# A change to a kernel

A Trainium2 kernel in Tile. Each change is traced through the code before it is run; then its result is given, and at the end why.

## The inputs

From the reference program:

~~~python
kernel_name = 'mk_xattn_seq_d2_seqx_r4_39c4d2'
~~~

The reference program's inputs, by name, type and shape:

~~~text
x: float32 [16, 128, 512]
ctx_2048: float32 [16, 128, 512]
L0_xattn_ln1_w: float32 [512]
L0_xattn_ln1_b: float32 [512]
L0_xattn_ln2_w: float32 [512]
L0_xattn_ln2_b: float32 [512]
L0_xattn_maa_x: float32 [512]
L0_xattn_maa_w1: float32 [512, 160]
L0_xattn_maa_w2: float32 [5, 32, 512]
L0_xattn_maa_stack: float32 [1, 5, 512]
L0_xattn_time_decay: float32 [512]
L0_xattn_td_w1: float32 [512, 64]
L0_xattn_td_w2: float32 [64, 512]
L0_xattn_u: float32 [32, 16, 1]
L0_xattn_Wr: float32 [512, 512]
L0_xattn_Wk: float32 [512, 512]
L0_xattn_Wv: float32 [512, 512]
L0_xattn_Wg: float32 [512, 512]
L0_xattn_Wo: float32 [512, 512]
L0_xattn_gn_w: float32 [512]
L0_xattn_gn_b: float32 [512]
L0_xattn_ffn_maa_k: float32 [512]
L0_xattn_ffn_maa_r: float32 [512]
L0_xattn_Wfk: float32 [512, 512]
L0_xattn_Wfr: float32 [512, 512]
L0_xattn_Wfv: float32 [512, 512]
L1_xattn_Wn: float32 [128, 128]
L1_xattn_bn: float32 [128]
L1_xattn_Wm: float32 [128, 128]
L1_xattn_bm: float32 [128]
L1_xattn_Wl: float32 [128, 128]
L1_xattn_bl: float32 [128]
L1_xattn_Wo: float32 [128, 128]
L1_xattn_bo: float32 [128]
~~~

## The kernel

This version passes the check below.

~~~python
from contextlib import ExitStack
import concourse.bass as bass
import concourse.tile as tile
from concourse import mybir
from concourse._compat import with_exitstack
FP = mybir.dt.float32
FPR = mybir.dt.float32r
I32 = mybir.dt.int32
AF = mybir.ActivationFunctionType
ALU = mybir.AluOpType
AX = mybir.AxisListType
B, L, E, H, S = 16, 128, 512, 32, 16
EPS = 1e-5
(V_LN1W, V_LN1B, V_MAAX, V_TD, V_U, V_GNW, V_GNB, V_LN2W, V_LN2B, V_FMK, V_FMR) = range(11)
NV = 11
n = 2
G = B // n
NT = n * L
LEV = (1, 2, 4, 8, 16)
WOFF = {2: 0, 4: 64, 8: 96, 16: 112, 32: 120}
OFF = [0, 1, 2, 3, 4, 4]
ORDER = [3, 4, 2, 1, 0, 5]
DLY = [0.6, 0.2, 0.0, 0.4, 0.8, 0.4]
EARLY = {0: [0, 1], 1: [2, 3, 4], 2: [5, 6, 7]}
LASTX = 2
@with_exitstack
def rwkv_xattn_kernel(ctx: ExitStack, tc: tile.TileContext, a: dict, out: bass.AP):
    nc = tc.nc
    const = ctx.enter_context(tc.tile_pool(name="const", bufs=1))
    small = ctx.enter_context(tc.tile_pool(name="small", bufs=4))
    ps = ctx.enter_context(tc.tile_pool(name="ps", bufs=1, space=bass.MemoryType.PSUM))
    dr = ctx.enter_context(tc.tile_pool(name="dr", bufs=2, space=bass.MemoryType.DRAM))
    sb = ctx.enter_context(tc.tile_pool(name="sb", bufs=2))
    sb1 = ctx.enter_context(tc.tile_pool(name="sb1", bufs=1))
    xpool = ctx.enter_context(tc.tile_pool(name="xp", bufs=3))
    PSB = dict(bx=2, c=2, pt=1, lv=1, ls=1, la=1)
    def T(tag, g=None, last=None):
        if g == G - 1 and last:
            tag = last
        return dict(tag=tag, bufs=PSB[tag])
    def load(name, shape, dt=FP):
        t = const.tile(shape, dt, name=name)
        nc.sync.dma_start(out=t, in_=a[name])
        return t
    def loadx(g):
        x = xpool.tile([128, n, 512], FP, name="x")
        nc.sync.dma_start(out=x, in_=a["x"][n * g : n * g + n].rearrange("b t e -> t b e"))
        return [x[:, b] for b in range(n)]
    x0 = loadx(0)
    ident = load("ident", [128, 128])
    vec = load("vec", [128, NV, 4])
    st = load("st", [128, 2, 4, B])
    w1 = load("maa_w1", [128, 4, 160])
    td1 = load("td_w1", [128, 4, 64])
    td2 = load("td_w2", [128, 512])
    l1w = load("l1w", [128, 4, 128])
    l1b = load("l1b", [128, 4])
    emat = load("emat", [128, 8])
    bdm = load("bdm", [128, 8, 16])
    lvm = load("lvm", [128, 5, 16], I32)
    dgm = load("dgm", [128, 32], I32)
    nc.vector.tensor_scalar(vec[:, V_GNW : V_GNB + 1, :], vec[:, V_GNW : V_GNB + 1, :], 0.5, None, ALU.mult)
    WnT, WmT, Wl, WoT = (l1w[:, i, :] for i in range(4))
    wcT = const.tile([128, 128], FP, name="wcT")
    cb = const.tile([128, 1], FP, name="cb")
    pc = ps.tile([128, 512], FP, name="pc", **T("ls"))
    nc.tensor.matmul(pc[:, 0:128], lhsT=Wl, rhs=WoT, start=True, stop=True)
    nc.tensor.matmul(pc[:, 128:129], lhsT=WoT, rhs=l1b[:, 2:3], start=True, stop=True)
    nc.vector.tensor_copy(wcT, pc[:, 0:128])
    nc.vector.tensor_tensor(cb, pc[:, 128:129], l1b[:, 3:4], ALU.add)
    mhalf = const.tile([128, 1], FP, name="mhalf")
    nc.gpsimd.memset(mhalf, -0.5)
    halft = const.tile([128, 1], FP, name="halft")
    nc.gpsimd.memset(halft, 0.5)
    stk = [const.tile([98, 5, 256], FPR, name=f"sk{i}") for i in range(2)]
    for sk in stk:
        nc.gpsimd.memset(sk[96:98].bitcast(FP), 1.0)
    KX = const.tile([128, 4 * n, 8, 64], FP, name="KX")
    VX = const.tile([128, 4, 4, 128], FP, name="VX")
    AM = const.tile([128, n, 32, 32], FP, name="AM")
    nc.gpsimd.memset(KX.rearrange("p a h s -> p (a h s)"), 0.0)
    nc.gpsimd.memset(VX.rearrange("p c q f -> p (c q f)"), 0.0)
    nc.gpsimd.memset(AM.rearrange("p b h s -> p (b h s)"), 0.0)
    def rownorm(dst, xap, tag, how, ssum=None):
        sm = lambda nm, w=1: small.tile([128, w], FP, name=nm, tag=tag + nm)
        rs, nb = sm("rs"), sm("nb")
        lin = lambda o, i, scale, bias: nc.vector.tensor_scalar(o, i, scale, bias, ALU.mult, ALU.add)
        if how == "dve":
            st6, mv = sm("st6", 6), sm("mv", 2)
            nc.vector.bn_stats(st6, xap)
            nc.vector.bn_aggr(mv, st6)
            lin(nb, mv[:, 0:1], -1.0, 0.0)
            lin(rs, mv[:, 1:2], 1.0, EPS)
        else:
            if ssum is None:
                ssum = sm("su")
                nc.scalar.activation(dst, xap, AF.Identity, accum_out=ssum)
            lin(nb, ssum, -1.0 / E, 0.0)
            sq = sm("sq")
            nc.scalar.activation(dst, xap, AF.Square, bias=nb, accum_out=sq)
            lin(rs, sq, 1.0 / E, EPS)
        nc.gpsimd.tensor_tensor(rs, rs, mhalf[:, 0:1], ALU.pow)
        nc.vector.tensor_tensor(nb, nb, rs, ALU.mult)
        nc.scalar.activation(dst, xap, AF.Identity, bias=nb, scale=rs)
    def axpb(dst, x, vi, y):
        for cc in range(4):
            nc.vector.scalar_tensor_tensor(dst[:, cc], x[:, cc], vec[:, vi, cc : cc + 1], y[:, cc], ALU.mult, ALU.add)
    D = {}
    w2s = const.tile([98, 5, 512], FPR, name="w2s")
    def stack_w2():
        a2 = a["maa_w2"].rearrange("p f e -> p (f e)")
        ws = w2s.rearrange("p f e -> p (f e)")
        for i in range(3):
            c = slice(1024 * i, min(1024 * i + 1024, 2560))
            w2 = sb.tile([128, 1024], FP, name="w2", tag="wb")[:, 0 : c.stop - c.start]
            for r in range(3):
                nc.sync.dma_start(out=w2[32 * r : 32 * r + 32], in_=a2[:, c])
            for r in (0, 64, 32):
                nc.vector.tensor_copy(ws[r : r + 32, c], w2[r : r + 32])
            nc.vector.tensor_tensor(ws[32:64, c], w2[32:64], ws[32:64, c].bitcast(FP), ALU.subtract)
        ms = sb.tile([128, 1024], FP, name="ms", tag="wb")[0:5]
        nc.sync.dma_start(out=ms[:, 0:512], in_=a["maa_stack"].rearrange("p f e -> (p f) e"))
        msh = sb.tile([128, 512], FPR, name="msh", tag="wb")[0:5]
        nc.vector.tensor_copy(msh, ms[:, 0:512])
        msl = sb.tile([128, 512], FPR, name="msl", tag="wc")[0:5]
        nc.vector.tensor_tensor(msl, ms[:, 0:512], msh.bitcast(FP), ALU.subtract)
        msD = dr.tile([2, 5, 512], FP, name="msD", bufs=1)
        nc.sync.dma_start(out=msD[0], in_=msh.bitcast(FP))
        nc.sync.dma_start(out=msD[1], in_=msl.bitcast(FP))
        nc.sync.dma_start(out=w2s[96:98].bitcast(FP), in_=msD)
    wvc = dr.tile([2, 128, 2, 512], FP, name="wvc", bufs=1)
    def center_wv():
        for m2 in range(2):
            wvs = sb.tile([128, 2, 512], FP, name="wvs", tag="wb")
            nc.sync.dma_start(out=wvs, in_=a["Wv"][m2])
            wv = wvs.rearrange("p m (h j) -> p (m h) j", j=16)
            mj = small.tile([128, 64], FP, name="mj", bufs=1)
            nc.vector.tensor_reduce(mj, wv, AX.X, ALU.add)
            nc.vector.tensor_scalar(mj, mj, 1.0 / S, None, ALU.mult)
            nc.vector.tensor_tensor(wv, wv, mj[:, :, None].to_broadcast([128, 64, 16]), ALU.subtract)
            nc.sync.dma_start(out=wvc[m2], in_=wvs)
    def norm_T(xs, sidx, vw, vb, g, xT, how, ssum):
        xn = []
        for b in range(n):
            t = sb.tile([128, 512], FP, name="xn", tag="xn")
            rownorm(t, xs[b], "ln", how, ssum[b])
            xn.append(t)
        nc.gpsimd.tensor_copy(xT[:, :, :, 0], st[:, sidx, :, n * g : n * g + n])
        for c0 in range(0, 4, 2):
            pt = ps.tile([128, 2, n, 128], FP, name="pt", **T("pt"))
            for c in range(2):
                for b in range(n):
                    nc.tensor.transpose(pt[:, c, b], xn[b][:, 128 * (c0 + c) : 128 * (c0 + c) + 128], ident)
            for c in range(2):
                cc = c0 + c
                nc.scalar.activation(xT[:, cc, :, 1:129], pt[:, c], AF.Identity,
                                     bias=vec[:, vb, cc : cc + 1], scale=vec[:, vw, cc : cc + 1])
    def wpair(nm, m2):
        late = nm in ("Wo", "Wfk", "Wfr", "Wfv")
        t = sb.tile([128, 2, 512], FP, name="wb", tag="wc" if late else "wb", bufs=2)
        nc.sync.dma_start(out=t, in_=wvc[m2] if nm == "Wv" else a[nm][m2])
        return t
    def proj(nm, xm, m2):
        pj = ps.tile([128, 2, NT], FP, name="pj", **T("bx"))
        wb = wpair(nm, m2).rearrange("p m (c f) -> p m c f", c=4)
        for m in range(2):
            for cc in range(4):
                nc.tensor.matmul(pj[:, m], lhsT=wb[:, m, cc, :], rhs=xm[:, cc], start=cc == 0, stop=cc == 3)
        return pj.rearrange("p c (b t) -> p c b t", b=n)
    def stageB(g):
        x = x0 if g == 0 else loadx(g)
        D.setdefault(g, {})
        yield
        xaT = sb.tile([128, 4, n, 129], FP, name="xaT")
        norm_T(x, 1, V_LN1W, V_LN1B, g, xaT, "dve", (None, None))
        yield
        sx = sb.tile([128, 4, n, 128], FP, name="sx")
        nc.vector.tensor_tensor(sx, xaT[:, :, :, 0:128], xaT[:, :, :, 1:129], ALU.subtract)
        xq = sb.tile([128, 4, n, 128], FP, name="xq", tag="xm")
        axpb(xq, sx, V_MAAX, xaT[:, :, :, 1:129])
        if g == 0:
            stack_w2()
        p1 = ps.tile([128, 2, NT], FP, name="p1", **T("bx"))
        for k, f in enumerate((128, 32)):
            for cc in range(4):
                nc.tensor.matmul(p1[0:f, k], lhsT=w1[:, cc, 128 * k : 128 * k + f], rhs=xq[:, cc], start=cc == 0,
                                 stop=cc == 3)
        thh = sb.tile([128, 2, NT], FPR, name="thh", tag="wb")
        th = sb.tile([128, 2, NT], FP, name="th", tag="xn")
        thl = sb.tile([128, 2, NT], FPR, name="thl", tag="wb")
        thD = dr.tile([2, 160, NT], FP, name="thD")
        for k, f in enumerate((128, 32)):
            nc.scalar.activation(th[0:f, k], p1[0:f, k], AF.Tanh)
            nc.scalar.copy(thh[0:f, k], th[0:f, k])
            nc.vector.tensor_tensor(thl[0:f, k], th[0:f, k], thh[0:f, k].bitcast(FP), ALU.subtract)
        for v, t in enumerate((thh, thl)):
            for k, f in enumerate((128, 32)):
                nc.sync.dma_start(out=thD[v, 128 * k : 128 * k + f], in_=t[0:f, k].bitcast(FP))
        sk = stk[g % 2]
        for q in range(3):
            nc.sync.dma_start(out=sk[32 * q : 32 * q + 32].bitcast(FP),
                              in_=thD[q // 2].rearrange("(f p) t -> p f t", p=32))
        D[g].update(xaT=xaT, sx=sx)
        if g == 0:
            center_wv()
        yield
    JORD = [0, 3, 1, 2, 4]
    def stageB2(g):
        d = D[g]
        xaT, sx, sk = d["xaT"], d["sx"], stk[g % 2]
        mixed = {}
        def mix(j):
            t = mixed.pop(j) if j in mixed else mix_(j)
            i = JORD.index(j)
            if i < 4:
                mixed[JORD[i + 1]] = mix_(JORD[i + 1])
            return t
        def mix_(j):
            xm = sb.tile([128, 4, n, 128], FP, name="xm", tag="xm")
            for c2 in range(2):
                px = ps.tile([128, 2, NT], FP, name="px", **T("bx"))
                for c in range(2):
                    cc = 2 * c2 + c
                    nc.tensor.matmul(px[:, c], lhsT=w2s[:, j, 128 * cc : 128 * cc + 128], rhs=sk[:, j],
                                     start=True, stop=True)
                sl = slice(2 * c2, 2 * c2 + 2)
                nc.vector.tensor_tensor(xm[:, sl], px.rearrange("p c (b t) -> p c b t", b=n), sx[:, sl], ALU.mult)
                nc.vector.tensor_tensor(xm[:, sl], xm[:, sl], xaT[:, sl, :, 1:129], ALU.add)
            return xm
        def do_w():
            xm = mix(1)
            pd = ps.tile([128, L], FP, name="pd", **T("bx"))
            for cc in range(4):
                for b in range(n):
                    nc.tensor.matmul(pd[64 * b : 64 * b + 64], lhsT=td1[:, cc, :], rhs=xm[:, cc, b], start=cc == 0,
                                     stop=cc == 3)
            dt = sb1.tile([128, L], FP, name="dt")
            nc.scalar.activation(dt, pd, AF.Tanh)
            w = sb1.tile([128, 4, n, 128], FP, name="w")
            pw = [ps.tile([128, 4, L], FP, name="pw", **T("bx")) for _ in range(n)]
            for m in range(4):
                for b in range(n):
                    f = slice(64 * b, 64 * b + 64)
                    nc.tensor.matmul(pw[b][:, m], lhsT=td2[f, 128 * m : 128 * m + 128], rhs=dt[f], start=True, stop=True)
            for m in range(4):
                for b in range(n):
                    nc.scalar.activation(w[:, m, b], pw[b][:, m], AF.Exp, bias=vec[:, V_TD, m : m + 1])
            nc.scalar.activation(w, w, AF.Exp, scale=-1.0)
            d["w"] = w
        def chan(nm, j, name):
            xm = mix(j)
            t = sb.tile([128, 4, n, 128], FP, name=name)
            for m2 in range(2):
                nc.scalar.copy(t[:, 2 * m2 : 2 * m2 + 2], proj(nm, xm, m2))
            d[name] = t
        def do_v():
            xm = mix(2)
            wbs = [wpair("Wv", m2) for m2 in range(2)]
            vt = sb.tile([128, n, 512], FP, name="vt")
            for b in range(n):
                pv = ps.tile([128, 512], FP, name="pv", **T("bx"))
                for m in range(4):
                    nc.tensor.matmul(pv, lhsT=xm[:, m, b], rhs=wbs[m // 2][:, m % 2], start=m == 0, stop=m == 3)
                nc.scalar.copy(vt[:, b], pv)
            d["vt"] = vt
        def do_g():
            xm = mix(4)
            gt = sb1.tile([128, 4, n, 128], FP, name="gt", tag="gt")
            for m2 in range(2):
                pj4 = proj("Wg", xm, m2)
                sl = slice(2 * m2, 2 * m2 + 2)
                nc.scalar.activation(gt[:, sl], pj4, AF.Tanh, scale=0.5)
                nc.vector.scalar_tensor_tensor(gt[:, sl], gt[:, sl], 1.0, pj4, ALU.add, ALU.mult)
            gD = dr.tile([128, 4, n, 128], FP, name="gD", bufs=4)
            nc.sync.dma_start(out=gD, in_=gt)
            d["gD"] = gD
        for j in JORD:
            (lambda: chan("Wk", 0, "k"), do_w, do_v, lambda: chan("Wr", 3, "r"), do_g)[j]()
            yield
    def stageR(g):
        d = D[g]
        k, r, w, vt = d["k"], d["r"], d["w"], d["vt"]
        wl = sb1.tile([128, 4 * n, 124], FP, name="wl")
        src = w.rearrange("p c b t -> p (c b) t")
        for m in LEV:
            v = src.rearrange("p a (k s) -> p a k s", s=2)
            dst = wl[:, :, WOFF[2 * m] : WOFF[2 * m] + 64 // m]
            nc.vector.tensor_tensor(dst, v[:, :, :, 0], v[:, :, :, 1], ALU.mult)
            src = dst
        kf, rf = (t.rearrange("p c b t -> p (c b) t") for t in (k, r))
        s0 = sb1.tile([128, n, 4, 16], FP, name="s0")
        nc.sync.dma_start(out=s0.rearrange("p b c j -> p (b c j)"), in_=a["s0"][g])
        sm = small.tile([128, n, 4], FP, name="sm")
        nc.vector.tensor_reduce(sm, s0, AX.X, ALU.add)
        nc.vector.tensor_scalar(sm, sm, 1.0 / S, None, ALU.mult)
        nc.vector.tensor_tensor(s0, s0, sm[:, :, :, None].to_broadcast([128, n, 4, 16]), ALU.subtract)
        P = sb1.tile([128, 4, n, 128], FP, name="P", tag="at")
        for cc in range(4):
            nc.vector.scalar_tensor_tensor(P[:, cc], r[:, cc], vec[:, V_U, cc : cc + 1], k[:, cc], ALU.mult, ALU.mult)
        def expand(li):
            m = LEV[li]
            ks = sb1.tile([128, 4 * n, 64], FP, name="ks", tag="sq")
            nc.scalar.copy(ks.rearrange("p a (q m) -> p a q m", m=m),
                           kf.rearrange("p a (q s m) -> p a q s m", s=2, m=m)[:, :, :, 0])
            for h in range(8):
                p = slice(16 * h, 16 * h + 16)
                nc.sync.dma_start(out=KX[p, :, h], in_=ks[p])
        def wblock(m, half):
            if m == 1:
                return w.rearrange("p c b (q s) -> p (c b) q s", s=2)[:, :, :, half : half + 1]
            v = wl[:, :, WOFF[m] : WOFF[m] + 128 // m].rearrange("p a (q s) -> p a q s", s=2)[:, :, :, half : half + 1]
            return v if m == 1 else v.to_broadcast([128, 4 * n, 64 // m, m])
        def decay(t, m, half):
            v = t.rearrange("p a (q s m) -> p a q s m", s=2, m=m)[:, :, :, half]
            nc.vector.tensor_tensor(v, v, wblock(m, 1 - half), ALU.mult)
        expand(0)
        decay(kf, 1, 0)
        pd = ps.tile([128, n, 32], FP, name="pdg", **T("lv"))
        for b in range(n):
            for cc in range(4):
                nc.tensor.matmul(pd[:, b, 8 * cc : 8 * cc + 8], lhsT=P[:, cc, b], rhs=emat, start=True, stop=True)
        yield
        for b in range(n):
            nc.vector.copy_predicated(AM[:, b], dgm[:, None, :].to_broadcast([128, 32, 32]),
                                      pd[:, b, :, None].to_broadcast([128, 32, 32]))
        yield
        for li, m in enumerate(LEV):
            pl = []
            for b in range(n):
                t = ps.tile([128, 512], FP, name="pl", **T("lv"))
                for cc in range(4):
                    for c in range(4):
                        cs = slice(32 * c, 32 * c + 32)
                        nc.tensor.matmul(t[cs, 128 * cc : 128 * cc + 128], lhsT=r[:, cc, b, cs],
                                         rhs=KX[:, n * cc + b, :, 16 * c : 16 * c + 16], start=True, stop=True)
                nc.vector.copy_predicated(
                    AM[:, b].rearrange("p h (q s m) -> p h q s m", s=2, m=m)[:, :, :, 0],
                    lvm[:, li].rearrange("p (q m) -> p q m", m=m)[:, None].to_broadcast([128, 32, 16 // m, m]),
                    t.rearrange("p (h q m) -> p h q m", h=32, m=m))
                yield
            decay(rf, m, 1)
            if li < 4:
                expand(li + 1)
                decay(kf, 2 * m, 0)
            yield
        y = sb1.tile([128, n, 512], FP, name="y")
        var = small.tile([128, n, 32], FP, name="var", bufs=2)
        for b in range(n):
            for c in range(4):
                for q in range(4):
                    nc.sync.dma_start(out=VX[32 * q : 32 * q + 32, c, q], in_=vt[32 * c : 32 * c + 32, b, 128 * q : 128 * q + 128])
            pk = ps.tile([128, 512], FP, name="pk", **T("pt"))
            for cc in range(4):
                nc.tensor.transpose(pk[:, 128 * cc : 128 * cc + 128], k[:, cc, b], ident)
            kt = sb1.tile([128, 512], FP, name="kt")
            nc.scalar.copy(kt, pk)
            Sx = sb1.tile([128, 4, 4, 8, 16], FP, name="Sx")
            Sc = s0[:, b, :, None, :].to_broadcast([128, 4, 4, 16])
            def spread(c, src):
                o = Sx[:, c].rearrange("p m (a q) j -> p m a (q j)", a=2)
                nc.vector.tensor_tensor(o, src, bdm.rearrange("p (a q) j -> p a (q j)", a=2)[:, None].to_broadcast([128, 4, 2, 64]), ALU.mult)
            nc.vector.tensor_tensor(Sx[:, 0], s0[:, b, :, None, :].to_broadcast([128, 4, 8, 16]),
                                    bdm[:, None].to_broadcast([128, 4, 8, 16]), ALU.mult)
            vb = vt[:, b].rearrange("p (q x j) -> p x q j", q=4, x=8)
            yield
            for c in range(3):
                cs = slice(32 * c, 32 * c + 32)
                pu = ps.tile([128, 4, 4, 16], FP, name="pu", **T("lv"))
                for cc in range(4):
                    for hf in range(2):
                        f = slice(64 * hf, 64 * hf + 64)
                        nc.tensor.matmul(pu[f, cc], lhsT=kt[cs, 128 * cc + 64 * hf : 128 * cc + 64 * hf + 64],
                                         rhs=vb[cs, 2 * cc + hf], start=True, stop=True)
                wc = wl.rearrange("p (c b) s -> p c b s", b=n)[:, :, b, WOFF[32] + c]
                Sn = sb.tile([128, 4, 4, 16], FP, name="Sn")
                nc.vector.tensor_tensor(Sn, Sc, wc[:, :, None, None].to_broadcast([128, 4, 4, 16]), ALU.mult)
                nc.vector.tensor_tensor(Sn, Sn, pu, ALU.add)
                spread(c + 1, Sn.rearrange("p m q j -> p m (q j)")[:, :, None].to_broadcast([128, 4, 2, 64]))
                Sc = Sn
                yield
            at = sb1.tile([128, 8, 128], FP, name="at")
            for x4 in range(2):
                pa = ps.tile([128, 4, 128], FP, name="pa", **T("pt"))
                for x in range(4):
                    nc.tensor.transpose(pa[:, x], AM[:, b, 4 * (4 * x4 + x) : 4 * (4 * x4 + x) + 4].rearrange("p h s -> p (h s)"), ident)
                nc.scalar.copy(at[:, 4 * x4 : 4 * x4 + 4], pa)
            yield
            po = ps.tile([128, 512], FP, name="po", **T("lv"))
            for cc in range(4):
                for c in range(4):
                    cs = slice(32 * c, 32 * c + 32)
                    nc.tensor.matmul(po[cs, 128 * cc : 128 * cc + 128], lhsT=r[:, cc, b, cs],
                                     rhs=Sx[:, c, cc].rearrange("p h j -> p (h j)"), start=True, stop=True)
                for x in (2 * cc, 2 * cc + 1):
                    for c in range(4):
                        cs = slice(32 * c, 32 * c + 32)
                        nc.tensor.matmul(po[cs, 64 * x : 64 * x + 64], lhsT=at[:, x, cs],
                                         rhs=VX[:, c, :, 16 * x : 16 * x + 16], start=False, stop=True,
                                         skip_group_check=True)
            yield
            nc.scalar.copy(y[:, b], po)
            sq = sb1.tile([128, 512], FP, name="sq")
            nc.scalar.activation(sq, y[:, b], AF.Square)
            nc.vector.tensor_reduce(var[:, b], sq.rearrange("p (h j) -> p h j", j=16), AX.X, ALU.add)
            yield
        v, t, rs = (small.tile([128, n, 32], FP, name=q, bufs=2) for q in ("gv", "gt", "gr"))
        nc.vector.tensor_scalar(v, var, 1.0 / S, EPS, ALU.mult, ALU.add)
        nc.vector.tensor_scalar(t.bitcast(I32), v.bitcast(I32), 1, None, ALU.logical_shift_right)
        nc.vector.tensor_scalar(rs.bitcast(I32), t.bitcast(I32), -1, 0x5F3759DF, ALU.mult, ALU.add)
        for _ in range(4):
            nc.vector.tensor_tensor(t, rs, rs, ALU.mult)
            nc.vector.scalar_tensor_tensor(t, t, -0.5, v, ALU.mult, ALU.mult)
            nc.vector.scalar_tensor_tensor(rs, t, 1.5, rs, ALU.add, ALU.mult)
        y4 = y.rearrange("p b (h j) -> p (b h) j", j=16)
        nc.vector.tensor_tensor(y4, y4, rs.rearrange("p b h -> p (b h)")[:, :, None].to_broadcast([128, n * 32, 16]), ALU.mult)
        d["y"] = y
        yield
    def stageC(g):
        d = D[g]
        x = d["x"] = loadx(g)
        d["ssum"] = [None, None]
        yT = sb1.tile([128, 4, n, 128], FP, name="yT")
        gt = sb1.tile([128, 4, n, 128], FP, name="gt2", tag="xk2")
        nc.sync.dma_start(out=gt, in_=d["gD"])
        for b in range(n):
            pt = ps.tile([128, 4, 128], FP, name="py", **T("pt"))
            for m in range(4):
                nc.tensor.transpose(pt[:, m], d["y"][:, b, 128 * m : 128 * m + 128], ident)
            for m in range(4):
                nc.scalar.activation(yT[:, m, b], pt[:, m], AF.Identity, bias=vec[:, V_GNB, m : m + 1],
                                     scale=vec[:, V_GNW, m : m + 1])
        nc.vector.tensor_tensor(yT, yT, gt, ALU.mult)
        xcT = sb1.tile([128, 4, n, 129], FP, name="xcT")
        sx2 = sb1.tile([128, 4, n, 128], FP, name="sx2")
        xk2 = sb1.tile([128, 4, n, 128], FP, name="xk2")
        def tokmajor(wname, act, use):
            wbs = [wpair(wname, m2) for m2 in range(2)]
            for b in range(n):
                pt = ps.tile([128, 512], FP, name="ptk", **T("c"))
                for m in range(4):
                    nc.tensor.matmul(pt, lhsT=act[:, m, b], rhs=wbs[m // 2][:, m % 2], start=m == 0, stop=m == 3)
                use(b, pt)
        def add(b, y, nm):
            su = small.tile([128, 1], FP, name=nm)
            nc.vector.scalar_tensor_tensor(x[b], y, 1.0, x[b], ALU.mult, ALU.add, accum_out=su)
            return su
        ssum = [None, None]
        def use_o(b, p):
            ssum[b] = add(b, p, "su2")
        tokmajor("Wo", yT, use_o)
        yield
        norm_T(x, 0, V_LN2W, V_LN2B, g, xcT, "act", ssum)
        xc = xcT[:, :, :, 1:129]
        nc.vector.tensor_tensor(sx2, xcT[:, :, :, 0:128], xc, ALU.subtract)
        axpb(xk2, sx2, V_FMK, xc)
        axpb(sx2, sx2, V_FMR, xc)
        yield
        kk = sb1.tile([128, 4, n, 128], FP, name="kk", tag="yT")
        for m2 in range(2):
            pj = ps.tile([128, 2, NT], FP, name="pj", **T("c"))
            wb = wpair("Wfk", m2).rearrange("p m (c f) -> p m c f", c=4)
            for m in range(2):
                for cc in range(4):
                    nc.tensor.matmul(pj[:, m], lhsT=wb[:, m, cc, :], rhs=xk2[:, cc], start=cc == 0, stop=cc == 3)
            q = kk[:, 2 * m2 : 2 * m2 + 2]
            nc.scalar.activation(q, pj.rearrange("p c (b t) -> p c b t", b=n), AF.Relu)
            nc.scalar.activation(q, q, AF.Square)
        yield
        def use_r(b, p):
            t = sx2[:, :, b]
            nc.scalar.activation(t, p.rearrange("p (c t) -> p c t", c=4), AF.Tanh, scale=0.5)
            nc.scalar.activation(t, t, AF.Identity, scale=0.5, bias=halft)
        tokmajor("Wfr", sx2, use_r)
        yield
        def use_f(b, p):
            r = sx2[:, :, b]
            nc.vector.tensor_tensor(r, r, p.rearrange("p (c t) -> p c t", c=4), ALU.mult)
            xv = x[b].rearrange("p (c t) -> p c t", c=4)
            su = small.tile([128, 1], FP, name="su3")
            nc.vector.scalar_tensor_tensor(xv, r, 1.0, xv, ALU.mult, ALU.add, accum_out=su)
            d["ssum"][b] = su
        tokmajor("Wfv", kk, use_f)
        yield
    def inorm(xap, tag, how, ssum=None, tile_=dict(tag="l1n", bufs=1)):
        xn = sb.tile([128, 512], FP, name="l1n", **tile_)
        rownorm(xn, xap, tag, how, ssum)
        return xn
    def context(g, b):
        i = b % 2
        xs = sb1.tile([128, 512], FP, name="xs", tag=("yT", "xk2")[i])
        nc.sync.dma_start(out=xs, in_=a["ctx"][n * g + b])
        xsn = inorm(xs, "xs", "dve", None, dict(tag="e", bufs=2))
        mv = sb1.tile([128, 1024], FP, name="MVe", tag=("xcT", "sx2")[i])
        pm = ps.tile([128, 512], FP, name="pm", **T("ls"))
        nc.tensor.matmul(pm, lhsT=WmT, rhs=xsn, start=True, stop=True)
        nc.scalar.activation(mv[:, 0:512], pm, AF.Identity, bias=l1b[:, 1:2])
        pV = ps.tile([128, 512], FP, name="pV", **T("la"))
        for sc in range(4):
            sl = slice(128 * sc, 128 * sc + 128)
            nc.tensor.matmul(pV[:, sl], lhsT=xs[:, sl], rhs=wcT, start=True, stop=True)
        nc.scalar.copy(mv[:, 512:1024], pV)
        mvD = dr.tile([128, 1024], FP, name="mvD", bufs=16)
        nc.sync.dma_start(out=mvD, in_=mv)
        D.setdefault(g, {}).setdefault("mvD", []).append(mvD)
    def stageE(gs):
        for g in gs:
            for b in range(n):
                context(g, b)
                yield
    def stageX(g):
        d = D[g]
        d["MV"] = []
        for b in range(n):
            if g == G - 1:
                mv = sb.tile([128, 1024], FP, name="MVl", tag="xm")
            else:
                mv = sb.tile([128, 1024], FP, name="MV")
            nc.sync.dma_start(out=mv, in_=d["mvD"][b])
            d["MV"].append(mv)
            yield
    def stageLb(g, b):
        d = D[g]
        xb = d["x"][b]
        mv = d["MV"][b]
        Mm, Vc = mv[:, 0:512], mv[:, 512:1024].rearrange("p (c t) -> p c t", c=4)
        xh = inorm(xb, "xh", "act", d["ssum"][b])
        pn = ps.tile([128, 512], FP, name="pn", **T("ls", g, ("pt", "bx")[b]))
        nc.tensor.matmul(pn, lhsT=WnT, rhs=xh, start=True, stop=True)
        Mn = sb.tile([128, 512], FP, name="Mn")
        nc.scalar.activation(Mn, pn, AF.Identity, bias=l1b[:, 0:1])
        for tt in range(4):
            tsl = slice(128 * tt, 128 * tt + 128)
            pS = ps.tile([128, 512], FP, name="pS", **T("ls", g, ("c", "lv")[b]))
            nc.tensor.matmul(pS, lhsT=Mn[:, tsl], rhs=Mm, start=True, stop=True)
            nm = small.tile([128, 3], FP, name="nm")
            nc.vector.tensor_reduce(nm[:, 0:1], pS, AX.X, ALU.max, negate=True)
            e = sb.tile([128, 512], FP, name="e")
            nc.scalar.activation(e, pS, AF.Exp, bias=nm[:, 0:1], accum_out=nm[:, 1:2])
            nc.vector.reciprocal(nm[:, 2:3], nm[:, 1:2])
            nc.scalar.activation(e, e, AF.Identity, scale=nm[:, 2:3])
            pA = ps.tile([128, 4, 128], FP, name="pA", **T("la", g, ("ls", "la")[b]))
            for sc in range(4):
                nc.tensor.transpose(pA[:, sc], e[:, 128 * sc : 128 * sc + 128], ident)
            AT = sb1.tile([128, 4, 128], FP, name="AT")
            nc.scalar.copy(AT, pA)
            pO = ps.tile([128, 128], FP, name="pO", **T("la", g, ("pt", "bx")[b]))
            for sc in range(4):
                nc.tensor.matmul(pO, lhsT=Vc[:, sc], rhs=AT[:, sc], start=sc == 0, stop=sc == 3)
            nc.vector.scalar_tensor_tensor(xb[:, tsl], pO, cb, xb[:, tsl], ALU.add, ALU.add)
            yield
        nc.sync.dma_start(out=out[n * g + b], in_=xb)
        yield
    def stageL(g):
        gens = [stageLb(g, b) for b in range(n)]
        while gens:
            for q in list(gens):
                try:
                    next(q)
                except StopIteration:
                    gens.remove(q)
            yield
    def interleave(streams):
        live = [[0, cnt, gen, dl, key] for gen, cnt, dl, key in streams]
        while live:
            live.sort(key=lambda s: s[3] + s[0] / s[1])
            s = next(s for s in live if all((q, s[4][1]) in done for q in NEED[s[4][0]]))
            try:
                next(s[2])
                s[0] += 1
            except StopIteration:
                live.remove(s)
                done.add(s[4])
    ST = [(stageB, 3), (stageB2, 5), (stageR, 30), (stageC, 5), (stageL, 6), (stageX, 2)]
    NEED = [(), (0,), (1,), (2,), (3, 5), (), ()]
    done = set()
    def step_of(k, g):
        if k == 5 and g == G - 1:
            return g + LASTX
        return g + OFF[k]
    for step in range(G + max(OFF)):
        streams = []
        for k in ORDER:
            for g in range(G):
                if step_of(k, g) == step:
                    streams.append((ST[k][0](g), ST[k][1], DLY[k], (k, g)))
        if step in EARLY:
            gs = EARLY[step]
            streams.append((stageE(gs), 2 * len(gs), 1, (6, step)))
        interleave(streams)
def _prep(np, inp):
    f = lambda nm: np.asarray(inp[nm])
    def rows(w):
        return w.reshape(4, 128, -1).transpose(1, 0, 2)
    def pairs(w):
        return w.reshape(2, 2, 128, 512).transpose(0, 2, 1, 3)
    def blocks(w):
        return pairs(w.reshape(4, 128, 4, 128).transpose(2, 1, 0, 3).reshape(4, 128, 512))
    L0 = lambda nm: f("L0_xattn_" + nm)
    L1 = lambda nm: f("L1_xattn_" + nm)
    r = {}
    r["x"] = f("x")
    ctx = f("ctx_2048")
    r["ctx"] = ctx
    for nm in ("Wk", "Wr", "Wg", "Wfk"):
        r[nm] = blocks(L0(nm).T)
    r["Wv"] = pairs(L0("Wv").T.reshape(512, 8, 4, 16).transpose(0, 2, 1, 3).reshape(512, 512))
    for nm in ("Wo", "Wfr", "Wfv"):
        r[nm] = pairs(L0(nm).T)
    r["maa_w1"] = rows(L0("maa_w1"))
    r["td_w1"] = rows(L0("td_w1"))
    r["td_w2"] = np.concatenate([L0("td_w2")] * 2)
    r["maa_w2"] = L0("maa_w2").transpose(1, 0, 2)
    r["maa_stack"] = L0("maa_stack").reshape(1, 5, 512)
    vs = [L0("ln1_w"), L0("ln1_b"), L0("maa_x"), L0("time_decay"), L0("u").reshape(512), L0("gn_w"),
          L0("gn_b"), L0("ln2_w"), L0("ln2_b"), L0("ffn_maa_k"), L0("ffn_maa_r")]
    r["vec"] = np.stack(vs).reshape(NV, 4, 128).transpose(2, 0, 1)
    r["st"] = ctx[:, 0:2].reshape(B, 2, 4, 128).transpose(3, 1, 2, 0)
    s0 = ctx[:, 2:18].reshape(G, n, 4, 8, 16, 16)
    r["s0"] = s0.transpose(0, 3, 4, 1, 2, 5).reshape(G, 128, n * 64)
    r["l1w"] = np.stack([L1("Wn").T, L1("Wm").T, L1("Wl"), L1("Wo").T], axis=1)
    r["l1b"] = np.stack([L1("bn"), L1("bm"), L1("bl"), L1("bo")], axis=1)
    r["ident"] = np.eye(128, dtype=np.float32)
    p = np.arange(128)
    r["emat"] = (p[:, None] // 16 == np.arange(8)).astype(np.float32)
    r["bdm"] = np.repeat(r["emat"][:, :, None], 16, 2)
    t = p % 32
    q = np.arange(16)
    lv = []
    for m in LEV:
        s = q // m * 2 * m + q % m
        lv.append((t[:, None] // (2 * m) == s // (2 * m)) & (t[:, None] % (2 * m) >= m))
    r["lvm"] = np.stack(lv, 1).astype(np.int32)
    r["dgm"] = (t[:, None] == np.arange(32)).astype(np.int32)
    return {k: np.ascontiguousarray(v) for k, v in r.items()}
def kernel(**inputs):
    import numpy as _np
    import concourse.bacc as _bacc
    import concourse.tile as _tile
    from concourse import mybir as _mybir
    from concourse.bass_utils import run_bass_kernel_spmd as _run
    nc = _bacc.Bacc("TRN2", target_bir_lowering=False, num_devices=1, dynamic_dma_scratch_size=1024)
    arrays, args = {}, {}
    for name, v in _prep(_np, inputs).items():
        arrays[f"in_{name}_dram"] = v
        args[name] = nc.dram_tensor(f"in_{name}_dram", v.shape, _mybir.dt.from_np(v.dtype), kind="ExternalInput").ap()
    o = nc.dram_tensor("out_0_dram", (B, L, E), FP, kind="ExternalOutput").ap()
    with _tile.TileContext(nc, schedule_with_timeline_sim=True) as tc:
        rwkv_xattn_kernel(tc, args, o)
    r = _run(nc, [arrays], core_ids=[0])
    return r.results[0]["out_0_dram"]
~~~

## The check

Each version is built for the chip and then run in the instruction-level simulator with its race detector on. The run must end, and the outputs must be finite and agree with the reference within bounds. A version can fail by a data race, a semaphore race, a deadlock, NaN or inf, wrong values, a read of memory that it has not written, or a refusal by the build. The simulator fills memory that was never written with NaN and refuses most reads of bytes that still belong to an earlier tile. Tile gives a tile its slot at its first write; tiles of one tag take their slots in the order in which the code first writes them, while other ready work may be reordered; a deadlock over slots is found when the kernel is built.

## Change 1, to the kernel above

~~~diff
--- before.py
+++ after.py
@@ -16,7 +16,8 @@
 n = 2
 G = B // n
 NT = n * L
-LEV = (1, 2, 4, 8, 16)
+PRO = (1, 2, 4, 8, 16)
+LEV = (4, 8, 16)
 WOFF = {2: 0, 4: 64, 8: 96, 16: 112, 32: 120}
 OFF = [0, 1, 2, 3, 4, 4]
 ORDER = [3, 4, 2, 1, 0, 5]
@@ -32,7 +33,7 @@
     dr = ctx.enter_context(tc.tile_pool(name="dr", bufs=2, space=bass.MemoryType.DRAM))
     sb = ctx.enter_context(tc.tile_pool(name="sb", bufs=2))
     sb1 = ctx.enter_context(tc.tile_pool(name="sb1", bufs=1))
-    xpool = ctx.enter_context(tc.tile_pool(name="xp", bufs=3))
+    xpool = ctx.enter_context(tc.tile_pool(name="xp", bufs=2))
     PSB = dict(bx=2, c=2, pt=1, lv=1, ls=1, la=1)
     def T(tag, g=None, last=None):
         if g == G - 1 and last:
@@ -46,7 +47,12 @@
         x = xpool.tile([128, n, 512], FP, name="x")
         nc.sync.dma_start(out=x, in_=a["x"][n * g : n * g + n].rearrange("b t e -> t b e"))
         return [x[:, b] for b in range(n)]
-    x0 = loadx(0)
+    def loadxn(g):
+        t = [sb.tile([128, 512], FP, name="xn") for _ in range(n)]
+        for b in range(n):
+            nc.sync.dma_start(out=t[b], in_=a["x"][n * g + b])
+        return t
+    x0 = loadxn(0)
     ident = load("ident", [128, 128])
     vec = load("vec", [128, NV, 4])
     st = load("st", [128, 2, 4, B])
@@ -55,9 +61,9 @@
     td2 = load("td_w2", [128, 512])
     l1w = load("l1w", [128, 4, 128])
     l1b = load("l1b", [128, 4])
-    emat = load("emat", [128, 8])
+    emat = load("emat", [128, 32])
     bdm = load("bdm", [128, 8, 16])
-    lvm = load("lvm", [128, 5, 16], I32)
+    lvm = load("lvm", [128, 3, 16], I32)
     dgm = load("dgm", [128, 32], I32)
     nc.vector.tensor_scalar(vec[:, V_GNW : V_GNB + 1, :], vec[:, V_GNW : V_GNB + 1, :], 0.5, None, ALU.mult)
     WnT, WmT, Wl, WoT = (l1w[:, i, :] for i in range(4))
@@ -78,6 +84,8 @@
     KX = const.tile([128, 4 * n, 8, 64], FP, name="KX")
     VX = const.tile([128, 4, 4, 128], FP, name="VX")
     AM = const.tile([128, n, 32, 32], FP, name="AM")
+    PP = const.tile([128, 4, 516], FP, name="PP")
+    nc.gpsimd.memset(PP.rearrange("p a f -> p (a f)"), 0.0)
     nc.gpsimd.memset(KX.rearrange("p a h s -> p (a h s)"), 0.0)
     nc.gpsimd.memset(VX.rearrange("p c q f -> p (c q f)"), 0.0)
     nc.gpsimd.memset(AM.rearrange("p b h s -> p (b h s)"), 0.0)
@@ -142,7 +150,7 @@
     def norm_T(xs, sidx, vw, vb, g, xT, how, ssum):
         xn = []
         for b in range(n):
-            t = sb.tile([128, 512], FP, name="xn", tag="xn")
+            t = xs[b] if how == "dve" else sb.tile([128, 512], FP, name="xn")
             rownorm(t, xs[b], "ln", how, ssum[b])
             xn.append(t)
         nc.gpsimd.tensor_copy(xT[:, :, :, 0], st[:, sidx, :, n * g : n * g + n])
@@ -168,7 +176,7 @@
                 nc.tensor.matmul(pj[:, m], lhsT=wb[:, m, cc, :], rhs=xm[:, cc], start=cc == 0, stop=cc == 3)
         return pj.rearrange("p c (b t) -> p c b t", b=n)
     def stageB(g):
-        x = x0 if g == 0 else loadx(g)
+        x = x0 if g == 0 else loadxn(g)
         D.setdefault(g, {})
         yield
         xaT = sb.tile([128, 4, n, 129], FP, name="xaT")
@@ -282,7 +290,7 @@
         k, r, w, vt = d["k"], d["r"], d["w"], d["vt"]
         wl = sb1.tile([128, 4 * n, 124], FP, name="wl")
         src = w.rearrange("p c b t -> p (c b) t")
-        for m in LEV:
+        for m in PRO:
             v = src.rearrange("p a (k s) -> p a k s", s=2)
             dst = wl[:, :, WOFF[2 * m] : WOFF[2 * m] + 64 // m]
             nc.vector.tensor_tensor(dst, v[:, :, :, 0], v[:, :, :, 1], ALU.mult)
@@ -294,9 +302,33 @@
         nc.vector.tensor_reduce(sm, s0, AX.X, ALU.add)
         nc.vector.tensor_scalar(sm, sm, 1.0 / S, None, ALU.mult)
         nc.vector.tensor_tensor(s0, s0, sm[:, :, :, None].to_broadcast([128, n, 4, 16]), ALU.subtract)
-        P = sb1.tile([128, 4, n, 128], FP, name="P", tag="at")
+        dg = PP.rearrange("p a (s q) -> p a s q", s=4)
+        four = lambda t, b, o, k: t[:, :, b].rearrange("p a (q s) -> p a s q", s=4)[:, :, o : o + k]
+        ru = sb1.tile([128, 4, n, 128], FP, name="ru", tag="at")
         for cc in range(4):
-            nc.vector.scalar_tensor_tensor(P[:, cc], r[:, cc], vec[:, V_U, cc : cc + 1], k[:, cc], ALU.mult, ALU.mult)
+            nc.scalar.activation(ru[:, cc], r[:, cc], AF.Identity, scale=vec[:, V_U, cc : cc + 1])
+        def pairs(b):
+            tt = lambda o, x, y: nc.vector.tensor_tensor(o, x, y, ALU.mult)
+            tt(dg[:, :, :, 0:128:4], four(ru, b, 0, 4), four(k, b, 0, 4))
+            tt(dg[:, :, 0:3, 1:129:4], four(r, b, 1, 3), four(k, b, 0, 3))
+            kw = sb1.tile([128, 4, 2, 32], FP, name="kw")
+            tt(kw, four(k, b, 0, 2), four(w, b, 1, 2))
+            tt(dg[:, :, 0:2, 2:129:4], four(r, b, 2, 2), kw)
+            tt(kw[:, :, 0], kw[:, :, 0], w[:, :, b, 2:128:4])
+            tt(dg[:, :, 0, 3:129:4], r[:, :, b, 3:128:4], kw[:, :, 0])
+            pq = ps.tile([128, 512], FP, name="pq", **T("lv"))
+            for cc in range(4):
+                nc.tensor.matmul(pq[32 * cc : 32 * cc + 32], lhsT=emat, rhs=PP[:, cc, 0:512], start=True, stop=True)
+            pc = sb1.tile([128, 512], FP, name="pc4", tag="kt")
+            nc.scalar.copy(pc, pq)
+            p4 = ps.tile([128, 4, 4, 32], FP, name="p4", **T("pt"))
+            for q in range(4):
+                nc.tensor.transpose(p4[:, q].rearrange("p c h -> p (c h)"), pc[:, 128 * q : 128 * q + 128], ident)
+            for cc in range(4):
+                nc.vector.copy_predicated(
+                    AM[:, b, 8 * cc : 8 * cc + 8].rearrange("p h (q s) -> p h q s", s=4),
+                    dgm.rearrange("p (q s) -> p q s", s=4)[:, None].to_broadcast([128, 8, 8, 4]),
+                    p4[:, :, cc, 0:8].rearrange("p s h -> p h s")[:, :, None].to_broadcast([128, 8, 8, 4]))
         def expand(li):
             m = LEV[li]
             ks = sb1.tile([128, 4 * n, 64], FP, name="ks", tag="sq")
@@ -313,16 +345,15 @@
         def decay(t, m, half):
             v = t.rearrange("p a (q s m) -> p a q s m", s=2, m=m)[:, :, :, half]
             nc.vector.tensor_tensor(v, v, wblock(m, 1 - half), ALU.mult)
+        for b in range(n):
+            pairs(b)
+            yield
+        decay(kf, 1, 0)
+        decay(kf, 2, 0)
         expand(0)
-        decay(kf, 1, 0)
-        pd = ps.tile([128, n, 32], FP, name="pdg", **T("lv"))
-        for b in range(n):
-            for cc in range(4):
-                nc.tensor.matmul(pd[:, b, 8 * cc : 8 * cc + 8], lhsT=P[:, cc, b], rhs=emat, start=True, stop=True)
-        yield
-        for b in range(n):
-            nc.vector.copy_predicated(AM[:, b], dgm[:, None, :].to_broadcast([128, 32, 32]),
-                                      pd[:, b, :, None].to_broadcast([128, 32, 32]))
+        decay(kf, 4, 0)
+        decay(rf, 1, 1)
+        decay(rf, 2, 1)
         yield
         for li, m in enumerate(LEV):
             pl = []
@@ -339,7 +370,7 @@
                     t.rearrange("p (h q m) -> p h q m", h=32, m=m))
                 yield
             decay(rf, m, 1)
-            if li < 4:
+            if li < 2:
                 expand(li + 1)
                 decay(kf, 2 * m, 0)
             yield
@@ -621,8 +652,8 @@
     r["l1b"] = np.stack([L1("bn"), L1("bm"), L1("bl"), L1("bo")], axis=1)
     r["ident"] = np.eye(128, dtype=np.float32)
     p = np.arange(128)
-    r["emat"] = (p[:, None] // 16 == np.arange(8)).astype(np.float32)
-    r["bdm"] = np.repeat(r["emat"][:, :, None], 16, 2)
+    r["emat"] = (p[:, None] // 16 == np.arange(32)).astype(np.float32)
+    r["bdm"] = np.repeat(r["emat"][:, 0:8, None], 16, 2)
     t = p % 32
     q = np.arange(16)
     lv = []
@@ -630,7 +661,7 @@
         s = q // m * 2 * m + q % m
         lv.append((t[:, None] // (2 * m) == s // (2 * m)) & (t[:, None] % (2 * m) >= m))
     r["lvm"] = np.stack(lv, 1).astype(np.int32)
-    r["dgm"] = (t[:, None] == np.arange(32)).astype(np.int32)
+    r["dgm"] = (t[:, None] // 4 == np.arange(32) // 4).astype(np.int32)
     return {k: np.ascontiguousarray(v) for k, v in r.items()}
 def kernel(**inputs):
     import numpy as _np
~~~

### Trace

1. The diff, hunk by hunk.
   - `PRO` takes the five decay levels; `LEV` shrinks to (4, 8, 16).
   - Pool `xp` goes from 3 to 2 buffers.
   - `loadxn` puts stageB's x into two `sb` tiles named `xn`; `x0` and stageB use it.
   - `emat` becomes [128, 32], `lvm` [128, 3, 16], `dgm` a 4x4 block mask.
   - Constant `PP` [128, 4, 516] is added and zeroed on GpSimd.
   - `norm_T` works in place for `"dve"`; for `"act"` it still takes `xn` tiles.
   - stageR gets `ru` (tag `at`), `kw`, `pq` (PSUM `lv`), `pc4` (tag `kt`), `p4` (PSUM `pt`) and `pairs`; two levels leave the loop, with new decays and yields.
   - `_prep` follows the new masks.

2. Do the `PP` indices give the right pairs? `dg` splits 516 into 4 x 129. Key s at lag d is at 129s + d + 4q = 128s + (4q + s + d), so block s holds time 4q+s+d. The largest is 3·129 + 124 = 511, inside `PP[:, cc, 0:512]`. Slices `1:129:4`, `2:129:4` and `3:129:4` have 32 elements each, as `four` gives. Lag 2 uses k[s]·w[s+1]·r[s+2]; lag 3 uses k[0]·w[1]·w[2]·r[3]. Unwritten cells are the memset's zeros. The indices agree.

3. Are the new PSUM operands legal? The `pq` matmuls have K=128, 32 output partitions at 0, 32, 64, 96 and 512 columns, one 2 KiB bank. Each starts its own group in its own quadrant, and the Trainium skill's PSUM page places has_written clearing per bank and quadrant. `pc` copies all 128 partitions, all written. The `p4` transposes turn partition 32cc+h into column 32cc+h and block s into time rows. `p4[:, :, cc, 0:8]` selects real heads, and `dgm` selects s//4 == t//4. No GpSimd instruction touches PSUM. This closes.

4. Is the decay state right when level 4 begins? Previously `expand` for m=4 ran after kf decays 1 and 2, with 4 following, and rf had decays 1 and 2. The new lines run `decay(kf, 1, 0)`, `decay(kf, 2, 0)`, `expand(0)`, `decay(kf, 4, 0)`, then rf 1 and 2. Both `pairs` calls read k and r before any of these. The last trip has li=2, m=16, and no expand. Levels 1 and 2 live inside 4x4 blocks, covered by `dgm`. Values agree.

5. Does SBUF hold it? Per partition: constants about 71,884 B, including PP 8,256. `sb` is 2·44,064 + 2,048 = 90,176. `sb1` is 53,152, including kw 1,024. `xp` is 8,192. `small`, at 32 B minimum slots, is 2,048 + 256 + 2,048 = 4,352. Rounding of small constants adds about 100. The sum is about 227,856. With 224 KiB less the 1,024 scratch given in the call, the room is about 228,200. About 300 B remain, so this closes narrowly.

6. Do two `xp` buffers suffice? Only stageC now calls `loadx`. In step g+3, stageC(g) fills one while stageL(g-1) uses the other; stageL(g-2) ended in step g+2. Two are enough.

7. Which tag do the new `xn` tiles use? `load` creates many live bufs=1 constants all assigned to variable `t`, separated only by `name=name`, so an explicit name supplies the tag. Thus `loadxn`, the `"act"` tiles and `th` (`tag="xn"`) share two slots of 2 KiB. In stageB, `loadxn(g)` writes both by DMA before the first `yield`; the transposes in `norm_T` free them only after the next resume.

8. Can stageC's `norm_T` fall between those two resumes? At step 3 the live streams are C(0), R(1), B2(2), B(3); C(0)'s need, R(0), is already done. The key is `s[3] + s[0] / s[1]`. C has delay 0.4, count 5: 0.4, then 0.4 + 0.2. B has delay 0.6, count 3: 0.6, then 0.933. In doubles 0.4 + 0.2 is 0.6000000000000001, above 0.6. So the order is C first part, B(3)'s `loadxn(3)`, C(0)'s `norm_T`, then B(3)'s `norm_T`. Even though C precedes B in `ORDER`, stable sorting does not help, since the keys differ.

9. What do the slots do then? First writes in tag `xn` go in code order: B(3) x[0], B(3) x[1], then C(0) xn[0], xn[1]. Earlier tiles, such as B(2)'s `th`, have finite readers and free their slots. C(0)'s first write of `xn`, the Square activation with `accum_out=sq`, needs B(3)'s x[0] to be released.

10. Could B(3)'s release happen ahead of C(0), since ready work may be reordered? The `bn_stats` and `bn_aggr` of B(3)'s in-place rownorm can. Its last readers are `nc.tensor.transpose(pt[:, c, b], xn[b]...)` into tag `pt`, with `pt=1`. First writes in `pt` also follow code order, and C(0)'s `norm_T` pt tile comes before B(3)'s. C(0)'s pt is first written by a transpose of C(0)'s xn[0]. The chain closes: C xn waits for the slot of B x; B x waits for B's transpose; that waits its turn and slot behind C's pt; C's pt waits for C xn.

11. Did the earlier form avoid this? Its `loadx(g)` put B's data in `xp`, and B's `xn` tiles were written and transposed within one `norm_T`, with no stream between. The split over a yield is new. Steps 0 to 2 contain no stageC, so the first meeting is at step 3, and it does not depend on timing.

12. Weighing: arithmetic, masks, PSUM placement and space close in steps 2 to 6. The cycle of steps 8 to 10 over tags `xn` and `pt` is certain on every schedule that keeps first-write order, and is met when the kernel is built. The forecast is a deadlock over slots found by the build.

Verdict before the run: it deadlocks (chance of passing: 8 in 100).

### Result

The version deadlocked.

~~~text
DeadlockException: Deadlock detected!
Tile x_3999 (needed by I-4000, InstDMACopy from kernel.py::48) is waiting for a slot of tag 'x' (without tag= or offset=, a tile's tag is its name) of pool 'xp' (bufs=2); all of that tag's slots are held by x_1991, x_2894.
Tile MV_4044 (needed by I-4045, InstDMACopy from kernel.py::549) is waiting for a slot of tag 'MV' (without tag= or offset=, a tile's tag is its name) of pool 'sb' (bufs=2); all of that tag's slots are held by MV_2939, MV_3340.
Tile xcT_2918 (needed by I-3070, InstTensorCopy from kernel.py::156) is waiting for a slot of tag 'xcT' (without tag= or offset=, a tile's tag is its name) of pool 'sb1' (bufs=1); all of that tag's slots are held by xcT_2015.
Tile wl_2573 (needed by I-2574, InstTensorTensor from kernel.py::296) is waiting for a slot of tag 'wl' (without tag= or offset=, a tile's tag is its name) of pool 'sb1' (bufs=1); all of that tag's slots are held by wl_1670.
Tile xn_2145 (needed by I-2150, InstActivation from kernel.py::108) is waiting for a slot of tag 'xn' (without tag= or offset=, a tile's tag is its name) of pool 'sb' (bufs=2); all of that tag's slots are held by xn_2141, xn_2142.
Tile wb_2473 (needed by I-2474, InstDMACopy from kernel.py::169) is waiting for a slot of tag 'wc' of pool 'sb' (bufs=2); all of that tag's slots are held by wb_2387, wb_2400.
Tile xaT_4447 (needed by I-4470, InstTensorCopy from kernel.py::156) is waiting for a slot of tag 'xaT' (without tag= or offset=, a tile's tag is its name) of pool 'sb' (bufs=2); all of that tag's slots are held by xaT_2435, xaT_3342.
Tile s0_3684 (needed by I-3685, InstDMACopy from kernel.py::300) is waiting for a slot of tag 's0' (without tag= or offset=, a tile's tag is its name) of pool 'sb1' (bufs=1); all of that tag's slots are held by s0_2579.
[cut]
~~~

## Trying a fix

Steps 8 to 10 found it: xn_2145, the first `xn` tile of C(0), waits at line 108 while xn_2141 and xn_2142, the tiles from `loadxn(3)`, hold both slots across the `yield`. The load must follow that `yield`; the cut message's other waits likely follow.

~~~diff
--- before.py
+++ after.py
@@ -177,7 +177,7 @@
         return pj.rearrange("p c (b t) -> p c b t", b=n)
     def stageB(g):
+        D.setdefault(g, {})
+        yield
         x = x0 if g == 0 else loadxn(g)
-        D.setdefault(g, {})
-        yield
         xaT = sb.tile([128, 4, n, 129], FP, name="xaT")
         norm_T(x, 1, V_LN1W, V_LN1B, g, xaT, "dve", (None, None))
~~~

Loads, in-place norms and transposes of B now stand in one segment, so C's `xn` and `pt` tiles come wholly before or after B's. `x0` stays outside, but no stageC runs until step 3. The tile `th` also lives within one segment. Yield counts, slots and space are unchanged. `ru` crosses a yield, yet only stageR uses tag `at`. The remaining risk is a value or race fault in `pairs` that the deadlock hid. Chance of passing: 86 in 100.

The patched version passed the check.

The run confirms that the deadlock is gone and that `pairs` and the narrow space pass with it, though the patched version was not run on a chip. The patch cures the fault. It gives up having the load of x one part ahead of `norm_T` for every g but 0. "The load must follow that `yield`" is too strong: dropping that `yield` would also put load and transposes in one part.

## Why change 1 failed

The rule is the stated one, first writes of a tag in code order, joined with the interleave keys in the code. Before the change, `stageB` held its x in `xp`, and its `xn` tiles were written and transposed within one `norm_T`, so no other stream could place a tile of `xn` or `pt` between them.

On a chip. The build stops while the instructions are being ordered, so no program exists and nothing reaches a chip.

The trace in hindsight. The forecast was right. Steps 8 to 10 decided it and hold. The message confirms the `xn` wait at an InstActivation with both slots held; the `pt` half rests on the code. Step 5's sums recount to 227,756 B plus its allowance of about 100 for rounding. The patched version settles the narrow space, the two `xp` buffers, the masks and the decay order for the check, because it keeps all of these and moves only the load. No second fault showed.

To carry over. When a load moves into a tag that another generator also writes, list the first writes and last readers on both sides of every `yield`, compute the interleave keys in doubles, and look for a second tag, here `pt` with its one slot, whose order of first writes closes a cycle.
